# Degree histogram index split on VectorE, and placement of the first layer-norm turn among the GNN weight splits on ScalarE and GpSimd

A Trainium2 kernel in raw Bass, reviewed for correctness before it was run.

## The reference

~~~python
import numpy as np
import jax
import jax.numpy as jnp
def _softmax(x, axis=-1):
    return jax.nn.softmax(x, axis=axis)
def _gelu(x):
    return jax.nn.gelu(x, approximate=True)
def _silu(x):
    return jax.nn.silu(x)
def _sigmoid(x):
    return jax.nn.sigmoid(x)
def _layernorm(x, axis=-1, eps=1e-05):
    m = jnp.mean(x, axis=axis, keepdims=True)
    v = jnp.var(x, axis=axis, keepdims=True)
    return (x - m) / jnp.sqrt(v + eps)
def _scatter_add(tgt, idx, src, axis=0):
    return tgt.at[idx].add(src)
def _segment_sum(src, seg, n):
    return jax.ops.segment_sum(src, seg, n)
kernel_name = 'mk_gnn_ffn_d1_gnn_r8_6e35b1'
def setup_inputs(seed: int=0):
    np.random.seed(seed)
    _w = jnp.asarray
    def _rec_inputs():
        import jax
        import jax.numpy as jnp
        _gk = jax.random.key(seed)
        x = -0.0003019 + 1 * jax.random.normal(jax.random.fold_in(_gk, 1), (1250, 1024), jnp.float32)
        src = jax.random.randint(jax.random.fold_in(_gk, 2), (20000,), 0, 1250, jnp.int32)
        dst = jnp.minimum((1250 * jax.random.uniform(jax.random.fold_in(_gk, 3), (20000,)) ** 2.0).astype(jnp.int32), 9999)
        _o = jnp.argsort(dst, stable=True)
        src = src[_o]
        dst = dst[_o]
        return (x, src, dst)
    x, src, dst = _rec_inputs()
    def _L0_gnn_setup():
        import jax, jax.numpy as jnp
        import numpy as np
        N = 2500
        E = 40000
        D_IN = 1024
        D_OUT = 1024
        key = jax.random.key(seed)
        k1, k2, k3, k4 = jax.random.split(key, 4)
        x = jax.random.normal(k1, (N, D_IN), dtype=jnp.float32)
        edge_index = jax.random.randint(k2, (2, E), 0, N, dtype=jnp.int64)
        W = jax.random.normal(k3, (D_OUT, D_IN), dtype=jnp.float32) * (1.0 / np.sqrt(D_IN))
        b = jax.random.normal(k4, (D_OUT,), dtype=jnp.float32) * 0.01
        return {'x': x, 'edge_index': edge_index, 'W': W, 'b': b}
    _L0_gnn_all = _L0_gnn_setup()
    _L0_gnn_in = {k: v for k, v in _L0_gnn_all.items() if k in ('W', 'b')}
    del _L0_gnn_all
    def _L0_ffn_setup():
        import jax, jax.numpy as jnp
        import numpy as np
        EPS = 1e-05
        def _quantize(W):
            gamma = jnp.mean(jnp.abs(W))
            return jnp.clip(jnp.round(W / (gamma + EPS)), -1.0, 1.0)
        key = jax.random.key(seed)
        k_x, k_w1, k_b1, k_w2, k_b2 = jax.random.split(key, 5)
        n_embd = 1024
        d_ff = 4 * n_embd
        B, S = (4, 512)
        bound1 = 1.0 / np.sqrt(n_embd)
        bound2 = 1.0 / np.sqrt(d_ff)
        x = jax.random.normal(k_x, (B, S, n_embd), dtype=jnp.float32)
        W1 = jax.random.uniform(k_w1, (d_ff, n_embd), jnp.float32, -bound1, bound1)
        b1 = jax.random.uniform(k_b1, (d_ff,), jnp.float32, -bound1, bound1)
        W2 = jax.random.uniform(k_w2, (n_embd, d_ff), jnp.float32, -bound2, bound2)
        b2 = jax.random.uniform(k_b2, (n_embd,), jnp.float32, -bound2, bound2)
        return {'x': x, 'W1': W1, 'b1': b1, 'W2': W2, 'b2': b2}
    _L0_ffn_all = _L0_ffn_setup()
    _L0_ffn_in = {k: v for k, v in _L0_ffn_all.items() if k in ('W1', 'b1', 'W2', 'b2')}
    del _L0_ffn_all
    return {'x': x, 'src': src, 'dst': dst, 'L0_gnn_W': _L0_gnn_in['W'], 'L0_gnn_b': _L0_gnn_in['b'], 'L0_ffn_W1': _L0_ffn_in['W1'], 'L0_ffn_b1': _L0_ffn_in['b1'], 'L0_ffn_W2': _L0_ffn_in['W2'], 'L0_ffn_b2': _L0_ffn_in['b2']}
def reference(x, src, dst, L0_gnn_W, L0_gnn_b, L0_ffn_W1, L0_ffn_b1, L0_ffn_W2, L0_ffn_b2):
    import jax
    import jax.numpy as jnp
    def _L0_gnn_ref(x, edge_index, W, b):
        import jax, jax.numpy as jnp
        import numpy as np
        N = 2500
        E = 40000
        D_IN = 1024
        D_OUT = 1024
        num_nodes = x.shape[0]
        self_idx = jnp.arange(num_nodes, dtype=edge_index.dtype)
        ei = jnp.concatenate([edge_index, jnp.stack([self_idx, self_idx], axis=0)], axis=1)
        row, col = (ei[0], ei[1])
        h = jnp.einsum('nd,od->no', x, W) + b
        deg = jnp.zeros((num_nodes,), dtype=h.dtype).at[row].add(1.0)
        deg_inv_sqrt = deg ** (-0.5)
        norm = deg_inv_sqrt[row] * deg_inv_sqrt[col]
        msg = norm[:, None] * h[col]
        out = jax.ops.segment_sum(msg, row, num_segments=num_nodes)
        return out
    def _L0_ffn_ref(x, W1, b1, W2, b2):
        import jax, jax.numpy as jnp
        import numpy as np
        EPS = 1e-05
        def _quantize(W):
            gamma = jnp.mean(jnp.abs(W))
            return jnp.clip(jnp.round(W / (gamma + EPS)), -1.0, 1.0)
        Wq1 = _quantize(W1)
        Wq2 = _quantize(W2)
        h = jax.nn.relu(jnp.einsum('bsd,fd->bsf', x, Wq1) + b1)
        out = jnp.einsum('bsf,df->bsd', h, Wq2) + b2
        return out
    edge_index = jnp.stack([src, dst])
    x = x + _L0_gnn_ref(_layernorm(x, axis=-1), edge_index, L0_gnn_W, L0_gnn_b)
    x = x + _L0_ffn_ref(_layernorm(x, axis=-1)[None], L0_ffn_W1, L0_ffn_b1, L0_ffn_W2, L0_ffn_b2)[0]
    return x
_drawn_inputs = setup_inputs
def setup_inputs(seed=0):
    import zlib
    import numpy as np
    out = dict(_drawn_inputs(seed))
    spreads = {}
    factors = {'L0_gnn_b': 7.337, 'L0_ffn_b1': 64.0, 'L0_ffn_b2': 64.0}
    for name, (base, spread) in spreads.items():
        noise = np.random.default_rng([zlib.crc32(name.encode()), seed]).standard_normal(out[name].shape)
        drawn = base * np.exp(spread * noise) if base else spread * noise
        out[name] = jnp.asarray(drawn.astype(out[name].dtype))
    for name, factor in factors.items():
        out[name] = (out[name] * factor).astype(out[name].dtype)
    return out
~~~

## The kernel before

This version gave wrong values:

~~~text
output 0 (1250, 1024): relative error 5.507e-02 (under 2e-2 is asked for); farthest at (1056, 1005): 1506.4771728515625 for -1482.013671875
~~~

Parts that the change does not touch are left out, as marked.

~~~python
from contextlib import ExitStack
import concourse.bass as bass
from concourse import mybir
F32 = mybir.dt.float32
F16 = mybir.dt.float16
BF16 = mybir.dt.bfloat16
F8 = mybir.dt.float8e4
I32 = mybir.dt.int32
ALU = mybir.AluOpType
ACT = mybir.ActivationFunctionType
AX = mybir.AxisListType
P = 128
NODES = 1250
EDGES = 20000
D = 1024
F = 4096
TILE = 125
NT = NODES // TILE
ET = EDGES // TILE
GROUP = 4
EG = ET // GROUP
KD = D // P
KF = F // P
HALF = D // 2
EPS = 1e-5
LNS = float(2 ** 10)
TOP = float(2 ** 14)
EXACT16 = 2048
DIGIT = 256.0
DIGIT_MAX = 127
EXPONENT = 0x7F800000
ROUND = 12582912.0
THIRD = 417
THIRDS = 3
COLS = THIRD * THIRDS
SLOT_S, SLOT_D = THIRD + 1, TILE + 1
SLOTS = 4 * GROUP
MAX_STEPS = EG // 2
FIELD_BITS = 7
FIELD = 2 ** FIELD_BITS
SHIFT = NT * MAX_STEPS + 2 * NT
BLOCKS = ((0, 500), (500, 500), (1000, 250))
WCH = D
NCH = D * F // (P * WCH)
WG_LOADS = 4
WG_K = KD // WG_LOADS
AMID, AFTER = range(2), range(2, KD)
WG_BEFORE = 6
RAW = 3
LOW = 32
HIGH = -(-NODES // LOW)
DEG_TILES = 32
DEG_CHUNKS = ET // DEG_TILES
A_WG = 2 * KD * NODES
A_SIZE = A_WG + 2 * KD * D
A_SRC = 4 * KD * TILE
A_DST = A_SRC + (SLOTS + 1) * SLOT_S
A_DIGITS = A_DST + SLOTS * SLOT_D + SLOTS % 2
B_H = 0
B_C = 2 * NT * D
B_CLO = B_C + NT * COLS
B_IOTA = B_CLO + NT * COLS // 2 + 1
B_IDX = B_IOTA + THIRD + 1
B_IOTA_DST = B_IDX + 2 * 4 * (ET + NT)
B_REST = B_IOTA_DST + TILE * GROUP
B_W2 = 0
B_HID = KF * D // 2
B_SIZE = B_HID + KF * 2 * BLOCKS[0][1]
TURN_BANK, H_BANK, C_BANK, SUM_BANK = 0, 2, 4, 7
AGG_BANKS = (4, 2)
UP_BANKS = (6, 7, 2, 3)
DOWN_BANKS = (4, 0)
def gnn_ffn(nc, x, src_t, dst_t, dst_g, wg_t, bg, w1_t, b1, w2_t, b2, out):
    ctx = ExitStack()
    with ctx:
        def sb(name, shape, dt):
            return ctx.enter_context(nc.sbuf_tensor(name, shape, dt))
        def sem(name):
            return ctx.enter_context(nc.semaphore(name))
        area_a = sb("area_a", [P, A_SIZE], F16)
        area_b = sb("area_b", [P, B_SIZE], F16)
        xt = sb("xt", [P, 2, D], F32)
        xn = sb("xn", [P, 2, D], F32)
        ev = sb("ev", [P, 2, D], F32)
        raw = sb("raw", [P, RAW, WCH], F32)
        brow = sb("brow", [P, D], F32)
        ident = sb("ident", [P, P], F32)
        ones = sb("ones", [P, P], F32)
        pcol = sb("pcol", [P, 1], F32)
        b1s = sb("b1s", [P, KF], F32)
        small = sb("small", [P, 96], F32)
        deg_rows = sb("deg_rows", [HIGH, LOW], F32)
        small_i = sb("small_i", [P, NT + 2], I32)
        ps = ctx.enter_context(nc.psum_tensor("ps", [P, 8, 512], F32))
        x1b = nc.dram_tensor("x1b", (NODES, D), F32).ap()
        degrees = nc.dram_tensor("degrees", (HIGH * LOW, 1), F32).ap()
        ln_t = area_a[:, 0:A_WG].rearrange("p (s k n) -> p s k n", s=2, k=KD)
        ln_r = area_a[:, 0:A_SRC].rearrange("p (u s k n) -> p u s k n", u=2, s=2, k=KD)
        wg = area_a[:, A_WG:A_SIZE].rearrange("p (s k n) -> p s k n", s=2, k=KD)
        wg_junk = area_a[:, A_WG:A_SIZE].bitcast(BF16)
        w1q = area_a[:, A_WG:A_SIZE].bitcast(F8).rearrange("p (k f) -> p k f", k=KD)
        wg_raw = area_b[:, 0:2 * KD * D].bitcast(F32).rearrange("p (k n) -> p k n", k=KD)
        h = area_b[:, B_H:B_C].rearrange("p (s j n) -> p s j n", s=2, j=NT)
        ct = area_b[:, B_C:B_CLO].rearrange("p (j n) -> p j n", j=NT)
# ... lines 105 to 113 left out
        idx = area_b[:, B_IDX:B_IOTA_DST].bitcast(F32).rearrange("p (a c) -> p a c", a=4)
        src_col, src_third, src_value = idx[:, 0, :], idx[:, 1, :], idx[:, 2, :]
        dst_16 = idx[:, 3, 0:ET // 2].bitcast(F16)
        dst_rel = idx[:, 3, ET // 2:ET].bitcast(F16)
        iota_dst = area_b[:, B_IOTA_DST:B_REST].rearrange("p (n g) -> p n g", g=GROUP)
        b_hi = B_C + DEG_CHUNKS * LOW * DEG_TILES
        b_rep = b_hi + DEG_CHUNKS * HIGH * DEG_TILES
        b_src = b_rep + HIGH * DEG_TILES
        hot_lo = area_b[:, B_C:b_hi].rearrange("p (r n c) -> p r n c", r=DEG_CHUNKS, c=DEG_TILES)
        hot_hi = area_b[:, b_hi:b_rep].rearrange("p (r n c) -> p r n c", r=DEG_CHUNKS, c=DEG_TILES)
        iota_rep = area_b[:, b_rep:b_src].rearrange("p (n c) -> p n c", c=DEG_TILES)
        src_lo = area_b[:, b_src:b_src + ET]
        src_hi = area_b[:, b_src + ET:b_src + 2 * ET]
        ident16 = area_b[:, B_REST:B_REST + P]
        wabs = area_b[:, B_REST + P:B_REST + P + 4 * NCH].bitcast(F32).rearrange(
# ... lines 129 to 131 left out
        tile_start = area_b[:, b_run + 8 * (NT + 1):b_run + 8 * (NT + 1) + 2 * NT].bitcast(F32)
        idx_i = ev[:, 0, 0:2 * ET].bitcast(I32)
        idx_g = ev[:, 0, 2 * ET:2 * ET + EDGES // EG].bitcast(I32)
        src_f = ev[:, 1, ET:2 * ET + NT]
        w2q = area_b[:, B_W2:B_HID].bitcast(F8).rearrange("p (f n) -> p f n", f=KF)
        hid = area_b[:, B_HID:B_SIZE].rearrange("p (f s n) -> p f s n", f=KF, s=2)
# ... lines 138 to 171 left out
        eps_set, deg_stored, deg_in = sem("eps_set"), sem("deg_stored"), sem("deg_in")
        wg_hi_done, wg_done = sem("wg_hi_done"), sem("wg_done")
        hot_done, hot_used = sem("hot_done"), sem("hot_used")
        deg_done, deg_root, peak_in, peak_done, degrees_done = (
# ... lines 176 to 204 left out
        def edge_tile(base, step, half):
            return nc.s_assert_within((base + step * 2 + (half - SHIFT)) * GROUP, 0, ET - GROUP,
                                      skip_runtime_bounds_check_because="first + 2 steps <= EG by the table")
        def passes_before(before, end, r):
# ... lines 209 to 215 left out
        SUMS = [7] * 6 + [6] * 3 + [4]
        QUANTS = [3] * 8 + [2, 1]
        EARLY = sum(QUANTS)
# ... lines 219 to 231 left out
        def chunk_src(n):
            w, m = n // NCH, n % NCH
            if w:
                return w2_t[m * P:(m + 1) * P, :]
            q, k = m // KD, m % KD
            return w1_t[k * P:(k + 1) * P, q * WCH:(q + 1) * WCH]
        def wait_chunk(eng, kind, n):
# ... lines 239 to 241 left out
        def quantised(n):
            w, m = n // NCH, n % NCH
            if w:
                return w2q[:, m, :]
            q, k = m // KD, m % KD
            return w1q[:, k, q * WCH:(q + 1) * WCH]
        def BESIDE(f):
# ... lines 249 to 254 left out
        def _(sp):
# ... lines 256 to 265 left out
            def load_x(k):
# ... lines 267 to 271 left out
                sp.dma_start(xt[0:TILE, k % 2, :], x[t * TILE:(t + 1) * TILE, :]).then_inc(x_in[k % 2], 16)
            sp.dma_start(idx_i[0:TILE, 0:ET], src_t).then_inc(edges_in, 16)
            sp.dma_start(idx_i[0:TILE, ET:2 * ET], dst_t).then_inc(edges_in, 16)
            sp.dma_start(idx_g[0:EG, :], dst_g).then_inc(edges_in, 16)
            for s in range(WG_LOADS):
                if s == 2:
                    load_x(0)
                sp.dma_start(wg_raw[:, s * WG_K:(s + 1) * WG_K, :],
                             wg_t[s * WG_K * P:(s + 1) * WG_K * P, :].rearrange("(k p) n -> p k n", p=P)
                             ).then_inc(wg_in[s], 16)
# ... lines 282 to 284 left out
            sp.wait_ge(deg_done, 1)
            sp.dma_start(degrees.rearrange("(p n) o -> p (n o)", n=LOW), deg_rows[:, :]).then_inc(deg_stored, 16)
            sp.wait_ge(deg_stored, 16)
            sp.dma_start(deg[0:TILE, :].unsqueeze(2), degrees[0:NODES, :].rearrange("(t p) o -> p t o", p=TILE),
# ... lines 289 to 294 left out
                        load_x(t + 3)
                    load_chunk()
            sp.wait_ge(h_out, NT)
            sp.dma_start(brow[:, :], b2.partition_broadcast(P)).then_inc(b2_in, 16)
            for i in range(NT):
                if 1 <= i < NT - 1:
                    load_x(NT + i + 1)
                for _ in range(QUANTS[i]):
                    load_chunk()
            for _ in range(2 * NCH - EARLY):
                load_chunk()
            for s in range(2):
                sp.wait_ge(x1b_stored[s], 16 * NT // 2)
            for i in range(NT):
                if i < 2:
                    sp.wait_ge(x1_done, NT)
                else:
                    sp.wait_ge(out_done, i + 1)
                sp.dma_start(xt[0:TILE, i % 2, :], x1b[i * TILE:(i + 1) * TILE, :]).then_inc(res_in[i % 2], 16)
                if i >= 2:
                    store_out(sp, i - 2)
            for i in (NT - 2, NT - 1):
                store_out(sp, i)
            for s in range(2):
                sp.wait_ge(stored[s], 16 * NT // 2)
        @block.gpsimd
        def _(pool):
            nc.gpsimd.iota(tile_start[:, :], pattern=[[TILE, NT]], base=0, channel_multiplier=0,
                           allow_small_or_imprecise_dtypes=True).then_inc(pcol_done, 1)
            nc.gpsimd.iota(pcol[:, :], pattern=[[1, 1]], base=0, channel_multiplier=1,
                           allow_small_or_imprecise_dtypes=True).then_inc(pcol_done, 1)
            nc.gpsimd.iota(iota[:, :], pattern=[[1, THIRD]], base=0, channel_multiplier=0,
                           allow_small_or_imprecise_dtypes=True).then_inc(iota_done, 1)
            nc.gpsimd.iota(iota_dst[:, :, :], pattern=[[1, TILE], [0, GROUP]], base=0, channel_multiplier=0,
                           allow_small_or_imprecise_dtypes=True)
            nc.gpsimd.iota(iota_rep[:, :, :], pattern=[[1, HIGH], [0, DEG_TILES]], base=0, channel_multiplier=0,
                           allow_small_or_imprecise_dtypes=True).then_inc(iota_done, 1)
            pool.wait_ge(votes_in, 1)
            nc.gpsimd.partition_all_reduce(voted, votes, P, bass.bass_isa.ReduceOp.max).then_inc(votes_done, 1)
            pool.wait_ge(peak_in, 1)
            nc.gpsimd.partition_all_reduce(peak_all, peak, P, bass.bass_isa.ReduceOp.max).then_inc(peak_done, 1)
            for k in range(KD):
                pool.wait_ge(wg_hi_done, k + 1)
                nc.gpsimd.tensor_tensor(wg[:, 1, k, :], wg_raw[:, k, :], wg[:, 0, k, :],
                                        ALU.subtract).then_inc(wg_done, 1)
            def ln_low(k):
                pool.wait_ge(turned_hi, k + 1)
                nc.gpsimd.tensor_tensor(
                    norm(k, 1), xn[:, k % 2, 0:KD * TILE].rearrange("p (b n) -> p b n", b=KD),
                    norm(k, 0), ALU.subtract).then_inc(ln_done, 1)
            def h_parts(t):
                pool.wait_ge(h_scaled, t + 1)
                nc.gpsimd.tensor_copy(h[0:TILE, 0, t, :], ev[0:TILE, t % 2, :]).then_inc(h_hi, 1)
                pool.wait_ge(h_hi, t + 1)
                nc.gpsimd.tensor_tensor(h[0:TILE, 1, t, :], ev[0:TILE, t % 2, :], h[0:TILE, 0, t, :],
                                        ALU.subtract).then_inc(h_ready, 1)
            ln_low(0)
            pool.wait_ge(degrees_done, 1)
            largest = load_peak(pool)
            for t in range(NT):
                if 1 <= t < NT - 1:
                    h_parts(t - 1)
                with pool.If(largest <= DIGIT_MAX):
                    pool.wait_ge(c_split, t + 1)
                    nc.gpsimd.tensor_tensor(digits[0:TILE, t % 2, 1, :], digits[0:TILE, t % 2, 1, :],
                                            ct[0:TILE, t, THIRD:2 * THIRD], ALU.subtract).then_inc(c_low, 1)
                if t + 1 < NT:
                    ln_low(t + 1)
            h_parts(NT - 2)
            h_parts(NT - 1)
            pool.wait_ge(b2_in, 16)
            for i in range(NT):
                if i == NT - 1:
                    ln_low(NT + i - 1)
                pool.wait_ge(xn_done, NT + i + 1)
                nc.gpsimd.tensor_tensor(ev[0:TILE, i % 2, :], ev[0:TILE, i % 2, :], brow[0:TILE, :],
                                        ALU.add).then_inc(x1b_done, 1)
                pool.wait_ge(x1b_done, i + 1)
                pool.dma_start(x1b[i * TILE:(i + 1) * TILE, :], ev[0:TILE, i % 2, :]).then_inc(x1b_stored[i % 2], 16)
                if 1 <= i < NT - 1:
                    ln_low(NT + i - 1)
            ln_low(2 * NT - 1)
        @block.scalar
        def _(act):
            def ln_std(k):
                act.wait_ge(var_done, k + 1)
                nc.scalar.activation(std[0:TILE, k % 2:k % 2 + 1], mean_var[0:TILE, k % 2, 1:2], ACT.Sqrt,
                                     scale=LNS ** -2, bias=eps[0:TILE, :]).then_inc(std_done, 1)
            def ln_hi(k):
                act.wait_ge(turned, k + 1)
                turned_ps = ps[:, TURN_BANK:TURN_BANK + 2, 0:4 * TILE]
                nc.scalar.activation(xn[:, k % 2, 0:KD * TILE].rearrange("p (a n) -> p a n", a=2), turned_ps, ACT.Copy)
                if k == NT:
                    act.wait_ge(h_done, NT)
                nc.scalar.activation(norm(k, 0).rearrange("p (a b) n -> p a b n", a=2),
                                     turned_ps.rearrange("p a (b n) -> p a b n", b=4),
                                     ACT.Copy).then_inc(turned_hi, 1)
            act.wait_ge(eps_set, 1)
            nc.scalar.activation(std[:, 1:2], eps[:, :], ACT.Sqrt)
            for s in range(WG_LOADS):
                act.wait_ge(wg_in[s], 16)
                nc.scalar.activation(wg_junk[:, s * WG_K * D:(s + 1) * WG_K * D],
                                     wg_raw[:, s * WG_K:(s + 1) * WG_K, :].rearrange("p k n -> p (k n)"),
                                     ACT.Square, accum_out=wg_sq[:, s:s + 1]).then_inc(squares_done, 1)
            act.wait_ge(b1_in, 16)
            nc.scalar.activation(wg_junk[:, KD * D:KD * D + KF], b1s[:, :], ACT.Square,
                                 accum_out=part[:, 2:3]).then_inc(squares_done, 1)
            act.wait_ge(bg_in, 16)
            nc.scalar.activation(wg_junk[:, KD * D + KF:KD * D + KF + D], brow[:, :], ACT.Square,
                                 accum_out=part[:, 3:4]).then_inc(squares_done, 1)
            act.wait_ge(sumsq_done, 1)
            nc.scalar.activation(root, sumsq, ACT.Sqrt).then_inc(root_done, 1)
            ln_std(0)
            act.wait_ge(scales_done, 1)
            for k in range(KD):
                if k == WG_BEFORE:
                    act.wait_ge(deg_in, 16)
                    nc.scalar.activation(dinv[0:TILE, :], deg[0:TILE, :], ACT.Sqrt).then_inc(deg_root, 1)
                nc.scalar.activation(wg[:, 0, k, :], wg_raw[:, k, :], ACT.Copy, scale=s_w).then_inc(wg_scaled, 1)
                act.wait_ge(wg_scaled, 2 * k + 1)
                nc.scalar.activation(wg_raw[:, k, :], wg_raw[:, k, :], ACT.Copy, scale=s_w).then_inc(wg_scaled, 1)
                act.wait_ge(wg_scaled, 2 * k + 2)
                act.sem_inc(wg_hi_done, 1)
            ln_hi(0)
            ln_std(1)
            def sum_chunks(first, number):
                for n in range(first, first + number):
                    chunk = wait_chunk(act, "sum", n)
                    nc.scalar.activation(chunk, chunk, ACT.Abs,
                                         accum_out=wabs[:, n // NCH, n % NCH:n % NCH + 1]).then_inc(w_summed, 1)
            def h_scale_up(t):
                act.wait_ge(h_out, t + 1)
                nc.scalar.activation(ev[0:TILE, t % 2, :], ev[0:TILE, t % 2, :], ACT.Copy,
                                     scale=h_scale[0:TILE, t:t + 1]).then_inc(h_scaled, 1)
            act.wait_ge(hot_used, DEG_CHUNKS)
            act.wait_ge(degrees_done, 1)
            largest = load_peak(act)
            n = 0
            for t in range(NT):
                if t >= 1:
                    h_scale_up(t - 1)
                if t + 2 < NT:
                    ln_std(t + 2)
                sum_chunks(n, 2)
                if t + 1 < NT:
                    ln_hi(t + 1)
                sum_chunks(n + 2, 2)
                with act.If(largest <= DIGIT_MAX):
                    act.wait_ge(c_split, t + 1)
                    nc.scalar.activation(ct[0:TILE, t, 2 * THIRD:COLS], digits[0:TILE, t % 2, 0, :], ACT.Copy,
                                         scale=1.0 / DIGIT)
                    act.wait_ge(c_low, t + 1)
                    nc.scalar.activation(ct[0:TILE, t, 0:THIRD], digits[0:TILE, t % 2, 1, :], ACT.Copy,
                                         scale=DIGIT).then_inc(c_hi, 1)
                with act.If(largest > DIGIT_MAX):
                    act.wait_ge(c_done, t + 1)
                    for r in range(THIRDS):
                        last = nc.scalar.activation(ct[0:TILE, t, r * THIRD:(r + 1) * THIRD],
                                                    ps[0:TILE, C_BANK + r, 0:THIRD], ACT.Copy)
                    last.then_inc(c_hi, 1)
                sum_chunks(n + 4, SUMS[t] - 4)
                n += SUMS[t]
            h_scale_up(NT - 1)
            def signs(m):
                w = m // NCH
# ... lines 460 to 468 left out
            for i in range(NT):
# ... lines 470 to 473 left out
                if i >= 1:
                    ln_hi(NT + i - 1)
            def hid_high(before, f, u, number):
                act.wait_ge(up_done, before + 1)
# ... lines 478 to 483 left out
            for b, (first, number) in enumerate(BLOCKS):
                if b:
                    act.wait_ge(down_done, first // TILE)
                if b == 0:
                    for f in range(KF):
# ... lines 489 to 491 left out
                        if f == 2:
                            ln_hi(2 * NT - 1)
                        if f == 0 or f == 2:
                            act.wait_ge(ln_done, 2 * NT - 1 + f // 2)
# ... lines 496 to 501 left out
        def _(dve):
# ... lines 503 to 512 left out
            dve.wait_ge(edges_in, 48)
            nc.vector.tensor_copy(src_f[0:TILE, 0:ET], idx_i[0:TILE, 0:ET])
            nc.vector.tensor_scalar(src_f[0:TILE, ET:ET + NT], tile_start[0:TILE, :], pcol[0:TILE, :], None, ALU.add)
            nc.vector.tensor_copy(dst_16[0:TILE, :], idx_i[0:TILE, ET:2 * ET])
            nc.vector.tensor_reduce(edge_max[0:EG, :], idx_g[0:EG, :], AX.X, ALU.max)
            settle(nc.vector.tensor_reduce(edge_min[0:EG, :], idx_g[0:EG, :], AX.X, ALU.min))
            nc.vector.tensor_scalar(rel_a[0:EG, :], tile_start[0:EG, :], edge_max[0:EG, :], None, ALU.is_le)
            settle(nc.vector.tensor_scalar(rel_b[0:EG, :], tile_start[0:EG, :], edge_min[0:EG, :], -float(TILE),
                                           ALU.subtract, ALU.is_gt))
            settle(nc.vector.tensor_tensor(rel_a[0:EG, :], rel_a[0:EG, :], rel_b[0:EG, :], ALU.mult))
            nc.vector.tensor_scalar(peak[0:EG, :], pcol[0:EG, :], -1.0, float(EG), ALU.mult, ALU.add)
            settle(nc.vector.tensor_scalar(peak_all[0:EG, :], pcol[0:EG, :], 1.0, None, ALU.add))
            nc.vector.tensor_scalar(votes[0:EG, 0:NT], rel_a[0:EG, :], peak_all[0:EG, :], None, ALU.mult)
            nc.vector.tensor_scalar(votes[0:EG, NT:2 * NT], rel_a[0:EG, :], peak[0:EG, :], None,
                                    ALU.mult).then_inc(votes_in, 1)
            def split(ins):
                ins.then_inc(parted, 1)
                parts[0] += 1
                dve.wait_ge(parted, parts[0])
            def ln_stats(k):
                s = k % 2
                if k < NT:
                    dve.wait_ge(x_in[s], 16 * (k // 2 + 1))
                    rows = xt[0:TILE, s, :]
                else:
                    rows = ev[0:TILE, s, :]
                for b in range(2):
                    last = nc.vector.bn_stats(stats[0:TILE, s, 6 * b:6 * b + 6], rows[:, b * HALF:(b + 1) * HALF])
                settle(last)
                nc.vector.bn_aggr(mean_var[0:TILE, s, :], stats[0:TILE, s, :]).then_inc(var_done, 1)
            def ln_apply(k):
                s = k % 2
                dve.wait_ge(std_done, k + 1)
                settle(nc.vector.reciprocal(rstd[0:TILE, s:s + 1], std[0:TILE, s:s + 1]))
                if k >= 2:
                    dve.wait_ge(ln_done, k - 1)
                rows = xt[0:TILE, s, :] if k < NT else ev[0:TILE, s, :]
                nc.vector.tensor_scalar(xn[0:TILE, s, :], rows, mean_var[0:TILE, s, 0:1], rstd[0:TILE, s:s + 1],
                                        ALU.subtract, ALU.mult).then_inc(xn_done, 1)
            dve.wait_ge(iota_done, 2)
            nc.vector.tensor_scalar(ident[:, :], iota[:, 0:P], pcol[:, :], None, ALU.is_equal)
            nc.vector.tensor_scalar(ident16[:, :], iota[:, 0:P], pcol[:, :], None,
                                    ALU.is_equal).then_inc(consts_done, 1)
            settle(nc.vector.tensor_scalar(src_hi[0:TILE, :], src_f[0:TILE, 0:ET], 1.0 / LOW, 0.5 / LOW - 0.5,
                                           ALU.mult, ALU.add))
            settle(nc.vector.tensor_scalar(src_hi[0:TILE, :], src_hi[0:TILE, :], ROUND, -ROUND, ALU.add, ALU.add))
            settle(nc.vector.scalar_tensor_tensor(src_lo[0:TILE, :], src_hi[0:TILE, :], -float(LOW),
                                                  src_f[0:TILE, 0:ET], ALU.mult, ALU.add))
            def degree_chunk(c):
                for hots, part_of in ((hot_lo, src_lo), (hot_hi, src_hi)):
                    n = hots.shape[2]
                    last = nc.vector.tensor_tensor(
                        hots[0:TILE, c, :, :], iota_rep[0:TILE, 0:n, :],
                        part_of[0:TILE, c * DEG_TILES:(c + 1) * DEG_TILES].unsqueeze(1).broadcast_to(
                            (TILE, n, DEG_TILES)), ALU.is_equal)
                last.then_inc(hot_done, 1)
            def square_sums():
                dve.wait_ge(squares_done, WG_LOADS + 2)
                nc.vector.tensor_copy(part[:, 1:2], part[:, 2:3])
                nc.vector.tensor_reduce(part[:, 0:1], wg_sq[:, :], AX.X, ALU.add).then_inc(squares_in, 1)
            for c in range(DEG_CHUNKS):
                degree_chunk(c)
            dve.wait_ge(hot_used, DEG_CHUNKS)
            nc.vector.tensor_scalar(deg_rows[0:HIGH, :], ps[0:HIGH, SUM_BANK, 0:LOW], 1.0, None,
                                    ALU.add).then_inc(deg_done, 1)
            dve.wait_ge(deg_done, 1)
            nc.vector.memset(peak, 0.0)
            settle(nc.vector.tensor_reduce(deg_max[0:HIGH, :], deg_rows[0:HIGH, :], AX.X, ALU.max))
            nc.vector.tensor_copy(peak[0:HIGH, :], deg_max[0:HIGH, :]).then_inc(peak_in, 1)
            dve.wait_ge(votes_done, 1)
            last_group, first_group = voted[:, 0:NT], voted[:, NT:2 * NT]
            settle(nc.vector.tensor_scalar(first_group, first_group, -1.0, float(EG), ALU.mult, ALU.add))
            settle(nc.vector.tensor_tensor(last_group, last_group, first_group, ALU.subtract))
            steps_all = last_group
            settle(nc.vector.tensor_scalar(steps_all, last_group, 0.5, 0.25, ALU.mult, ALU.add))
            settle(nc.vector.tensor_scalar(steps_all, steps_all, 2.0, ROUND, ALU.max, ALU.add))
            settle(nc.vector.tensor_scalar(steps_all, steps_all, -ROUND, None, ALU.add))
            settle(nc.vector.tensor_scalar(rel_a, steps_all, -2.0, float(EG), ALU.mult, ALU.add))
            nc.vector.tensor_tensor(first_group, first_group, rel_a, ALU.min)
            settle(nc.vector.tensor_scalar(rel_b, steps_all, 0.5, 0.25, ALU.mult, ALU.add))
            nc.vector.memset(run[:, :, :, :], 0.0)
            settle(nc.vector.tensor_scalar(rel_b, rel_b, ROUND, -ROUND, ALU.add, ALU.add))
            nc.vector.tensor_copy(run[:, 0, 0, 1:NT + 1], rel_b)
            settle(nc.vector.tensor_tensor(run[:, 0, 1, 1:NT + 1], steps_all, rel_b, ALU.subtract))
            a, shift = 0, 1
            while shift <= NT:
                nc.vector.tensor_copy(run[:, 1 - a, :, 0:shift], run[:, a, :, 0:shift])
# ... lines 600 to 607 left out
            nc.vector.scalar_tensor_tensor(small_i[:, 0:NT + 1], entry[:, :], float(FIELD), run[:, a, 1, :],
                                           ALU.mult, ALU.add).then_inc(table_done, 1)
            settle(nc.vector.tensor_scalar(src_third[0:TILE, :], src_f[0:TILE, :], float(THIRD), None, ALU.is_ge))
            settle(nc.vector.tensor_scalar(src_col[0:TILE, :], src_f[0:TILE, :], 2.0 * THIRD, None, ALU.is_ge))
            nc.vector.tensor_scalar(src_value[0:TILE, :], src_third[0:TILE, :], 1.0 - 1.0 / DIGIT, 1.0 / DIGIT,
                                    ALU.mult, ALU.add)
            settle(nc.vector.tensor_tensor(src_third[0:TILE, :], src_third[0:TILE, :], src_col[0:TILE, :], ALU.add))
            settle(nc.vector.scalar_tensor_tensor(src_value[0:TILE, :], src_col[0:TILE, :], DIGIT - 1.0,
                                                  src_value[0:TILE, :], ALU.mult, ALU.add))
            settle(nc.vector.scalar_tensor_tensor(src_col[0:TILE, :], src_third[0:TILE, :], -float(THIRD),
                                                  src_f[0:TILE, :], ALU.mult, ALU.add))
            square_sums()
            ln_stats(0)
# ... lines 621 to 662 left out
            def one_hots(base, start, end, s, waited):
                with dve.Fori(start, end) as step:
                    for v in range(2):
# ... lines 666 to 671 left out
                        for g in range(GROUP):
                            slot = (2 * s + v) * GROUP + g
                            last = nc.vector.tensor_scalar(one_src[0:TILE, slot, :], iota[0:TILE, :],
                                                           src_col[0:TILE, bass.ds(c + g, 1)],
                                                           src_value[0:TILE, bass.ds(c + g, 1)],
                                                           ALU.is_equal, ALU.mult)
                        last.then_inc(hot[s][v], 1)
            def self_hot(n):
                if n:
                    dve.wait_ge(self_used, n)
                nc.vector.tensor_scalar(one_self[0:TILE, :], iota[0:TILE, :], src_col[0:TILE, ET + t:ET + t + 1],
                                        src_value[0:TILE, ET + t:ET + t + 1],
                                        ALU.is_equal, ALU.mult).then_inc(self_done, 1)
            dve.wait_ge(degrees_done, 1)
            largest = load_peak(dve)
            for t in range(NT):
# ... lines 688 to 697 left out
                with dve.If(largest > DIGIT_MAX):
                    for r in range(THIRDS):
                        n = THIRDS * t + r
                        dve.drain().then_inc(masked, 1)
                        dve.wait_ge(masked, 2 * n + 1)
                        nc.vector.tensor_scalar(src_value[0:TILE, :], src_third[0:TILE, :], float(r), None,
                                                ALU.is_equal).then_inc(masked, 1)
                        dve.wait_ge(masked, 2 * n + 2)
# ... lines 706 to 721 left out
                with dve.If(largest <= DIGIT_MAX):
# ... lines 723 to 726 left out
                    high, rest = digits[0:TILE, t % 2, 0, :], digits[0:TILE, t % 2, 1, :]
                    split(nc.vector.tensor_scalar(high, packed, ROUND * DIGIT, -ROUND * DIGIT, ALU.add, ALU.add))
                    split(nc.vector.tensor_tensor(rest, packed, high, ALU.subtract))
                    nc.vector.tensor_scalar(ct[0:TILE, t, THIRD:2 * THIRD], rest, ROUND, -ROUND,
                                            ALU.add, ALU.add).then_inc(c_split, 1)
                with dve.If(largest > EXACT16):
                    dve.wait_ge(c_hi, t + 1)
                    for r in range(THIRDS):
                        nc.vector.tensor_tensor(ct_lo[0:TILE, t, r * THIRD:(r + 1) * THIRD],
                                                ps[0:TILE, C_BANK + r, 0:THIRD],
                                                ct[0:TILE, t, r * THIRD:(r + 1) * THIRD],
                                                ALU.subtract, saturate=False)
                dve.drain().then_inc(c_out, 1)
                if t + 1 < NT:
# ... lines 741 to 775 left out
            def hid_low(before, f, u, number):
                dve.wait_ge(hid_hi, before + 1)
                nc.vector.tensor_tensor(hid[:, bass.ds(f, 1), 1, 0:number], relu_tile(u, number),
                                        hid[:, bass.ds(f, 1), 0, 0:number], ALU.subtract).then_inc(relu_free, 1)
            for b, (first, number) in enumerate(BLOCKS):
                if b == 0:
# ... lines 782 to 806 left out
        def _(pe):
# ... lines 808 to 813 left out
            pe.wait_ge(consts_done, 1)
            for c in range(ET):
                chunk, n = c // DEG_TILES, c % DEG_TILES
                if n == 0:
                    pe.wait_ge(hot_done, chunk + 1)
                last = nc.tensor.matmul(ps[0:HIGH, SUM_BANK, 0:LOW], hot_hi[0:TILE, chunk, :, n],
                                        hot_lo[0:TILE, chunk, :, n], start=(c == 0), stop=(c == ET - 1))
                if c % DEG_TILES == DEG_TILES - 1:
                    last.then_inc(hot_used, 1)
                if c == ET - 1:
                    pe.wait_ge(squares_in, 1)
                    nc.tensor.matmul(ps[:, H_BANK + 1, 0:2], ones[:, :], part[:, 0:2], start=True,
                                     stop=True).then_inc(squares_sum, 1)
            def turn(k):
                pe.wait_ge(xn_done, k + 1)
                if k >= 1:
                    pe.wait_ge(turned_hi, k)
                for b in range(KD):
                    last = nc.tensor.transpose(ps[:, TURN_BANK + b // 4, (b % 4) * TILE:(b % 4 + 1) * TILE],
                                               xn[0:TILE, k % 2, b * P:(b + 1) * P], ident[0:TILE, 0:TILE])
                last.then_inc(turned, 1)
            turn(0)
            pe.wait_ge(table_done, 1)
            def first_product(t, ks=range(KD)):
                if ks[0] == 0:
                    pe.wait_ge(ln_done, t + 1)
                    if t >= 1:
                        pe.wait_ge(h_out, t)
                for k in ks:
                    if t == 0:
                        pe.wait_ge(wg_done, k + 1)
                    for s, v in ((0, 0), (0, 1), (1, 0)):
                        for c in range(2):
                            last = nc.tensor.matmul(ps[0:TILE, H_BANK + c, :], ln_r[:, t % 2, s, k, :],
                                                    wg[:, v, k, c * HALF:(c + 1) * HALF],
                                                    start=(k == 0 and s == 0 and v == 0),
                                                    stop=(k == KD - 1 and s == 1))
                if ks[-1] == KD - 1:
                    last.then_inc(h_done, 1)
            before = [0, 0]
# ... lines 854 to 941 left out
            for b, (first, number) in enumerate(BLOCKS):
# ... lines 943 to 946 left out
                for f in range(KF):
# ... lines 948 to 952 left out
                    if b == 0 and f % (WCH // P) == 0:
                        pe.wait_ge(w_quant, KD * (f * P // WCH + 1))
                    for k in range(KD):
                        for s in range(2):
                            last = nc.tensor.matmul(ps[:, UP_BANKS[f % 4], 0:number], w1q[:, k, f * P:(f + 1) * P],
                                                    ln_t[:, s, k, first:first + number],
                                                    start=(k == 0 and s == 0), stop=(k == KD - 1 and s == 1))
                    last.then_inc(up_done, 1)
                if b == 0:
# ... lines 962 to 980 left out
_INS = ["x", "src_t", "dst_t", "dst_g", "wg_t", "bg", "w1_t", "b1", "w2_t", "b2"]
def kernel(x, src, dst, L0_gnn_W, L0_gnn_b, L0_ffn_W1, L0_ffn_b1, L0_ffn_W2, L0_ffn_b2):
# ... lines 983 to 986 left out
    arrays = {
        "x": lay(x),
        "src_t": lay(np.asarray(src).reshape(ET, TILE).T),
        "dst_t": lay(np.asarray(dst).reshape(ET, TILE).T),
        "dst_g": lay(np.asarray(dst).reshape(EG, GROUP * TILE)),
        "wg_t": lay(np.asarray(L0_gnn_W).T),
# ... lines 993 to 999 left out
    args = [nc.dram_tensor(n, arrays[n].shape, mybir.dt.from_np(arrays[n].dtype), kind="ExternalInput").ap()
            for n in _INS]
    out = nc.dram_tensor("out", (NODES, D), F32, kind="ExternalOutput").ap()
# ... lines 1003 to 1006 left out
~~~

## The change

The split of each source index into a high and a low part keeps its scaled intermediate in fp32, using the not yet filled `src_value` columns as scratch; only the rounded high part goes to fp16. The layer norm's first transposed tile is also taken out of PSUM after three of the eight GNN weight chunks rather than after all of them. ScalarE runs `ln_hi(0)` at `k == WG_TURN`, and GpSimd runs `ln_low(0)` after its own chunk `WG_TURN`. The first product can then start while the later weight chunks are still being split.

~~~diff
--- before.py
+++ after.py
@@ -44,8 +44,9 @@
 NCH = D * F // (P * WCH)
 WG_LOADS = 4
 WG_K = KD // WG_LOADS
 AMID, AFTER = range(2), range(2, KD)
+WG_TURN = 3
 WG_BEFORE = 6
 RAW = 3
 LOW = 32
 HIGH = -(-NODES // LOW)
@@ -332,12 +333,8 @@
             pool.wait_ge(votes_in, 1)
             nc.gpsimd.partition_all_reduce(voted, votes, P, bass.bass_isa.ReduceOp.max).then_inc(votes_done, 1)
             pool.wait_ge(peak_in, 1)
             nc.gpsimd.partition_all_reduce(peak_all, peak, P, bass.bass_isa.ReduceOp.max).then_inc(peak_done, 1)
-            for k in range(KD):
-                pool.wait_ge(wg_hi_done, k + 1)
-                nc.gpsimd.tensor_tensor(wg[:, 1, k, :], wg_raw[:, k, :], wg[:, 0, k, :],
-                                        ALU.subtract).then_inc(wg_done, 1)
             def ln_low(k):
                 pool.wait_ge(turned_hi, k + 1)
                 nc.gpsimd.tensor_tensor(
                     norm(k, 1), xn[:, k % 2, 0:KD * TILE].rearrange("p (b n) -> p b n", b=KD),
@@ -347,9 +344,14 @@
                 nc.gpsimd.tensor_copy(h[0:TILE, 0, t, :], ev[0:TILE, t % 2, :]).then_inc(h_hi, 1)
                 pool.wait_ge(h_hi, t + 1)
                 nc.gpsimd.tensor_tensor(h[0:TILE, 1, t, :], ev[0:TILE, t % 2, :], h[0:TILE, 0, t, :],
                                         ALU.subtract).then_inc(h_ready, 1)
-            ln_low(0)
+            for k in range(KD):
+                pool.wait_ge(wg_hi_done, k + 1)
+                nc.gpsimd.tensor_tensor(wg[:, 1, k, :], wg_raw[:, k, :], wg[:, 0, k, :],
+                                        ALU.subtract).then_inc(wg_done, 1)
+                if k == WG_TURN:
+                    ln_low(0)
             pool.wait_ge(degrees_done, 1)
             largest = load_peak(pool)
             for t in range(NT):
                 if 1 <= t < NT - 1:
@@ -406,17 +408,18 @@
             nc.scalar.activation(root, sumsq, ACT.Sqrt).then_inc(root_done, 1)
             ln_std(0)
             act.wait_ge(scales_done, 1)
             for k in range(KD):
+                if k == WG_TURN:
+                    ln_hi(0)
                 if k == WG_BEFORE:
                     act.wait_ge(deg_in, 16)
                     nc.scalar.activation(dinv[0:TILE, :], deg[0:TILE, :], ACT.Sqrt).then_inc(deg_root, 1)
                 nc.scalar.activation(wg[:, 0, k, :], wg_raw[:, k, :], ACT.Copy, scale=s_w).then_inc(wg_scaled, 1)
                 act.wait_ge(wg_scaled, 2 * k + 1)
                 nc.scalar.activation(wg_raw[:, k, :], wg_raw[:, k, :], ACT.Copy, scale=s_w).then_inc(wg_scaled, 1)
                 act.wait_ge(wg_scaled, 2 * k + 2)
                 act.sem_inc(wg_hi_done, 1)
-            ln_hi(0)
             ln_std(1)
             def sum_chunks(first, number):
                 for n in range(first, first + number):
                     chunk = wait_chunk(act, "sum", n)
@@ -552,11 +555,11 @@
             dve.wait_ge(iota_done, 2)
             nc.vector.tensor_scalar(ident[:, :], iota[:, 0:P], pcol[:, :], None, ALU.is_equal)
             nc.vector.tensor_scalar(ident16[:, :], iota[:, 0:P], pcol[:, :], None,
                                     ALU.is_equal).then_inc(consts_done, 1)
-            settle(nc.vector.tensor_scalar(src_hi[0:TILE, :], src_f[0:TILE, 0:ET], 1.0 / LOW, 0.5 / LOW - 0.5,
+            settle(nc.vector.tensor_scalar(src_value[0:TILE, 0:ET], src_f[0:TILE, 0:ET], 1.0 / LOW, 0.5 / LOW - 0.5,
                                            ALU.mult, ALU.add))
-            settle(nc.vector.tensor_scalar(src_hi[0:TILE, :], src_hi[0:TILE, :], ROUND, -ROUND, ALU.add, ALU.add))
+            settle(nc.vector.tensor_scalar(src_hi[0:TILE, :], src_value[0:TILE, 0:ET], ROUND, -ROUND, ALU.add, ALU.add))
             settle(nc.vector.scalar_tensor_tensor(src_lo[0:TILE, :], src_hi[0:TILE, :], -float(LOW),
                                                   src_f[0:TILE, 0:ET], ALU.mult, ALU.add))
             def degree_chunk(c):
                 for hots, part_of in ((hot_lo, src_lo), (hot_hi, src_hi)):
~~~

## The check

The check is the build for the chip, then a run in the instruction-level simulator with its race detector on. The run must end, and the outputs must be finite and agree with the reference within bounds. The ways it can end:

A. it passes
B. a data race: two accesses to the same memory (SBUF, PSUM or DRAM) that nothing orders, a PSUM bank conflict among them
C. a semaphore race: a wait that different increments can meet, or an increment or clear that is not ordered with a wait and can change what the wait sees
D. deadlock or hang: instructions wait on each other for ever, whether the build finds the cycle, the simulator stops, or the run times out
E. NaN or inf turns up in an output or on the way
F. wrong values: finite, but they differ from the reference by more than the check allows
G. a read of memory that was never written or still holds another tile's data, or an access out of bounds
H. the build refuses the kernel: no space, an operand or instruction that the hardware rules do not allow, or a check of the builder such as low-precision accumulation
I. the chip stops the program with an error

## The review, before the run

**Index split, numerics.** The old code wrote `src/32 + 1/64 - 0.5` into fp16 `src_hi`. From 32 upwards fp16 steps by 1/32, so the 1/64 offset is a tie.
- Node 1056 (33·32) gives 32.515625. That rounds to 32.5, then to 32 by `ROUND`, so `src_lo` becomes 32 and matches no column.
- The same happens for offset 0 at high parts 33, 35, 37, 39 and for offset 31 at 33, 35, 37: seven nodes with degree 1.
- Seven wrong rows of 1250, plus neighbours that use their norm, fit the reported 5.5e-2, and the farthest row was 1056.

In fp32 the value is exact. It lies within 0.484375 of the high part at both ends, and 1249 gives 38.546875, which rounds to 39. The results 0..39 and 0..31 are exact in fp16.

**Scratch memory.** `src_value` is fp32 columns inside `B_IDX`..`B_IOTA_DST`, fp16 offsets 39664..41024. The degree buffers run from 20480 to 33600 (`src_hi` ends there), `wg_raw` ends at 16384, and `iota` lies at 39246..39663. `dst_16` is row 3 of `idx`; the scratch is row 2. No overlap.

Both instructions are wrapped in `settle`. The real `src_value` is written later on the same engine, after the scratch has been read. The shapes are [125, 160] on both sides.

**ScalarE `ln_hi(0)` at k = 3.** It waits for `turned` 1, which needs PE `turn(0)`, which needs `xn_done` 1 from `ln_apply(0)`.
- `ln_apply(0)` needs `std_done` 1; `ln_std(0)` precedes the loop.
- PE reaches `turn(0)` after `squares_in`, which is also settled before the loop.
- `ln_std(1)` remains after the loop, and nothing needed for `turned` 1 should depend on it.

**Least trusted place.** `deg_root` is incremented at k = 6, now behind the wait at k = 3. If VectorE waited for `deg_root` before `ln_apply(0)`, the two engines would block each other. That VectorE stretch is not shown. `ln_stats(0)` directly follows `square_sums()`, and `ln_std(0)` is issued before `scales_done`, so the natural order is `ln_apply(0)` right after the scales and the degree root afterwards. The degree path is otherwise free: `deg_in` comes from SP after `deg_done`, long before.

**GpSimd `ln_low(0)` after k = 3.** It waits for `turned_hi` 1. GpSimd has already waited for `wg_hi_done` 4, which ScalarE raises after `ln_hi(0)`, so this cannot block. Neither weight loop waits on `first_product`.

**First product now overlaps the splits.** `ln_done` 1 no longer implies all eight `wg_done`. PE still has `if t == 0: pe.wait_ge(wg_done, k + 1)` for each k.
- GpSimd raises `wg_done` after its low part, having waited on `wg_hi_done`.
- ScalarE raises that one only after `wg_scaled` reaches 2k + 2.

Both halves of chunk k are therefore ordered before PE reads them, and later chunks are at other addresses. The counts remain 8 `wg_done`, 16 `wg_scaled` and 8 `wg_hi_done`.

**Layer-norm buffers.** `ln_hi(0)` overwrites `xn[:, 0]` only after the transposes signal `turned`. `ln_r` occupies area_a 0..4000, away from `wg` at 20000 and up. PE needs `ln_done` 1, which follows `turned_hi` 1, so both halves are ordered. `ln_apply(2)` still waits for `ln_done` 1 before reusing slot 0. The totals of `turned_hi` and `ln_done` are unchanged.

**PSUM.** ScalarE reads banks 0 and 1, and `turn(1)` waits for `turned_hi` 1. The first product uses banks 2 and 3. The squares result in bank 3 feeds the scales that gate the weight loop, so its read comes first. The degree sum in bank 7 is untouched.

**Reuse of `wg_raw` by `h`.** `h_parts(0)` needs `h_scaled` 1, hence `h_done` 1, hence `wg_done` 8. Safe.

**Build.** `ln_low` is defined before the moved loop, `WG_TURN` is global, and the operands are plain fp32 and fp16 patterns already used elsewhere.

Chances: A 0.85, B 0.03, C 0.01, D 0.06, E 0.005, F 0.03, G 0.005, H 0.005, I 0.005.

Forecast: A

## The result

The version passed the check.

## Why

**What the change repaired.** The earlier run ended with 5.507e-02, farthest at row 1056. The old first step stored `src/32 + 1/64 - 0.5` in `src_hi`, a view of the fp16 `area_b`.

From 32 to 64, fp16 steps by 1/32, so a 1/64 offset is a tie. Node 1056 should give 32.515625 but is stored as 32.5. Adding `ROUND`, where fp32 steps by 1, ties again and falls to the even 32. `src_lo` then becomes 1056 - 32·32 = 32, and the columns of `hot_lo` stop at 31. No edge of that node is counted, and the `1.0` added into `deg_rows` stands alone.

The same arithmetic hits 1120, 1184 and 1248, and, with a high part one too large and a low part of -1, nodes 1087, 1151 and 1215. The farthest row is one of these seven.

**Why the new split is right.** `src_value` is a view through `.bitcast(F32)`, so the intermediate is exact: it differs from the high part by at most 0.484375. Only the rounded integer, 0 to 39, goes into fp16, where it is exact. Had the scratch been another fp16 view, the same tie would return (not run).

**Why the scratch is free.** `src_value` lies within fp16 offsets 39664 to 41024. The degree buffers end at 33600, and the space for `iota` ends at 39664. `dst_16` and `dst_rel` are row 3 of `idx`, the scratch row 2. The final values of `src_value` are written later on the same engine, and `settle` stands around the scratch's writer and its reader.

**The moved turn on ScalarE.** In code order `ln_hi(0)` now waits for `turned` at k = 3, and `deg_root` is raised after it, at k = 6. The first needs `ln_apply(0)` on VectorE, whose `std_done` comes from `ln_std(0)` before the loop. Had VectorE waited for `deg_root` before `ln_apply(0)`, neither engine would move. The run ended, so it does not.

**The moved `ln_low(0)` on GpSimd.** It stands after the loop's own wait for `wg_hi_done` 4. ScalarE raises that after `ln_hi(0)`, so `turned_hi` has its increment coming. ScalarE's own waits in this loop, on `turned`, `deg_in` and `wg_scaled`, are not on semaphores that the printed GpSimd code raises.

**The first product among the splits.** Before, GpSimd issued `ln_low(0)` after all eight low parts. Now `ln_done` 1 may come when only four are made. What protects PE is the wait per chunk:

`if t == 0:`
`pe.wait_ge(wg_done, k + 1)`

`wg_done` follows `wg_hi_done`, which follows both scaled copies of that chunk. Without this wait, leaning on `ln_done` alone, PE could read chunks of `wg` before their split (not run).

**What the evidence does not settle.** The two parts of the change were run only together. That the index split alone brings the error under the bound rests on the arithmetic and on row 1056. The passing error is not printed, and no timing is shown for the move. VectorE's order around `deg_root` is known only through the pass.

## On a chip

The repair rests on VectorE computing in fp32, which the Trainium skill's page "VectorE: DVE Perf Modes" states; that the chip rounds these ties as the simulator does is not run. Whether the earlier turn shortens the kernel on a chip is also not shown.

## The review in hindsight

The forecast was right. The deciding step was to work the old split out in fp16 at values above 32: 32.515625 becomes 32.5, then 32, and the low part 32 matches no column. It gave row 1056 as one of seven damaged rows, which agrees with the row the earlier run had reported, and it showed that the fp32 scratch removes the tie.

The second decisive step was to look for what the old order had given for free. The review saw that `ln_done` no longer implies all eight `wg_done`, and closed it with the wait on `wg_done, k + 1`.

The place it trusted least, `deg_root` behind the wait at k = 3, was the proper remaining doubt. It argued from the order of `square_sums()`, `ln_stats(0)` and `ln_std(0)`, and marked the VectorE stretch as not shown. The pass bears it out.

## What to carry to other kernels

When an intermediate is stored in fp16 before it is rounded, compare the format's step at the largest value with the smallest offset the rounding depends on; here the step of 1/32 from 32 upwards swallowed an offset of 1/64. Keep such intermediates in fp32, check that they are exact enough there, and store only the rounded integer, after checking that fp16 holds it exactly. When work is moved earlier in one engine's program, list what consumers had been getting from the old order, and check that each has a wait of its own. For any wait that moves earlier, also check which increments on the same engine now stand behind it.
